# A change to a kernel

A Trainium2 kernel in Tile. Each change is traced through the code before it is run; then its result is given, and at the end why.

## The inputs

From the reference program:

~~~python
kernel_name = 'mk_flamingo_gated_d1_seqx_r2_437b8b'
~~~

The reference program's inputs, by name, type and shape:

~~~text
x: float32 [8, 1024, 512]
ctx_768: float32 [8, 1024, 384]
g_xattn: float32 [1]
g_ffn: float32 [1]
L0_xattn_Wq: float32 [512, 512]
L0_xattn_Wk: float32 [384, 512]
L0_xattn_Wv: float32 [384, 512]
L0_xattn_Wo: float32 [512, 512]
L0_xattn_bo: float32 [512]
L0_ffn_Wq: float32 [512, 512]
L0_ffn_bq: float32 [512]
L0_ffn_Wk: float32 [512, 512]
L0_ffn_bk: float32 [512]
L0_ffn_Wv: float32 [512, 512]
L0_ffn_bv: float32 [512]
L0_ffn_Wp: float32 [512, 512]
L0_ffn_bp: float32 [512]
L0_ffn_Wr: float32 [15, 512]
L0_ffn_br: float32 [15]
L0_ffn_Ws: float32 [2, 512]
L0_ffn_bs: float32 [2]
L0_ffn_temperature: float32 [16, 1, 1]
L0_ffn_query_embedding: float32 [16, 1, 32]
~~~

## The kernel

This version passes the check below. Lines that stand in the diff are not repeated here, as marked.

~~~python
import math
from contextlib import ExitStack
import concourse.bass as bass
import concourse.tile as tile
from concourse import mybir
from concourse.bass import ts
from concourse.masks import make_identity
from concourse._compat import with_exitstack
F32 = mybir.dt.float32
BF16 = mybir.dt.bfloat16
AF = mybir.ActivationFunctionType
ALU = mybir.AluOpType
AX = mybir.AxisListType
P = 128
EPS = 1e-5
@with_exitstack
def tile_gated_block(
    ctx: ExitStack,
    tc: tile.TileContext,
    x: bass.AP,
    cT: bass.AP,
    g1: bass.AP,
    g2: bass.AP,
    wq1: bass.AP,
    wk1: bass.AP,
    wv1: bass.AP,
    wo1: bass.AP,
    bo1: bass.AP,
    wq2: bass.AP,
    bq2: bass.AP,
    wk2: bass.AP,
    bk2: bass.AP,
    wv2: bass.AP,
    bv2: bass.AP,
    wp2: bass.AP,
    bp2: bass.AP,
    wr2: bass.AP,
    br2: bass.AP,
    ws2: bass.AP,
    bs2: bass.AP,
    temp: bass.AP,
    qemb: bass.AP,
    out: bass.AP,
):
    nc = tc.nc
    B, N, D = x.shape
    DC = cT.shape[1]
    NT = N // P
    ND = D // P
    NDC = DC // P
    H = 512
    NH = N // H
    NQ = NT // NH
    HD1, HD2 = 64, 32
    NS = ws2.shape[1]
# ... lines 56 to 69 stand in the diff
        xt = xpool.tile([P, D], F32, tag=tag, name=f"{tag}_{b}_{t}", bufs=bufs)
        nc.sync.dma_start(out=xt, in_=x[b, ts(t, P), :])
        return xt
    def load_ctx(b):
        ct = big.tile([P, NDC, N], F32, tag="ctx", name=f"ctx_{b}")
        nc.sync.dma_start(out=ct, in_=cT[b].rearrange("(c p) n -> p c n", p=P))
        return ct
    def load_w(ap, name):
        k, m = ap.shape
        w = wpool.tile([P, k // P, m], F32, tag="wbig", name=name)
        nc.sync.dma_start(out=w, in_=ap.rearrange("(c p) m -> p c m", p=P))
        return w
    def load_wc(ap, c, name):
        w = wpool.tile([P, ap.shape[0] // P, P], F32, tag="wc", name=name, bufs=4)
        nc.sync.dma_start(out=w, in_=ap[:, ts(c, P)].rearrange("(c p) m -> p c m", p=P))
        return w
    wg2_sb = const.tile([P, ND, NG], F32, tag="wg2", name="wg2_sb")
    nc.gpsimd.dma_start(out=wg2_sb[:, :, 0:NS], in_=ws2.rearrange("(c p) m -> p c m", p=P))
    nc.gpsimd.dma_start(out=wg2_sb[:, :, NS:NG], in_=wr2.rearrange("(c p) m -> p c m", p=P))
    def load_row(ap, name):
        r = const.tile([P, ap.shape[0]], F32, tag=name, name=name)
        nc.scalar.dma_start(out=r, in_=ap.partition_broadcast(P))
        return r
    bo_b = load_row(bo1, "bo_b")
    bv_b = load_row(bv2, "bv_b")
    bp_b = load_row(bp2, "bp_b")
    bg_b = const.tile([P, NG], F32, tag="bg_b", name="bg_b")
    nc.scalar.dma_start(out=bg_b[:, 0:NS], in_=bs2.partition_broadcast(P))
    nc.scalar.dma_start(out=bg_b[:, NS:NG], in_=br2.partition_broadcast(P))
    tg1 = load_row(g1, "tg1")
    tg2 = load_row(g2, "tg2")
    def load_cols(ap, name):
        c = const.tile([P, ND], F32, tag=name, name=name)
        nc.scalar.dma_start(out=c, in_=ap.rearrange("(c p) -> p c", p=P))
        return c
    bq_c = load_cols(bq2, "bq_c")
    bk_c = load_cols(bk2, "bk_c")
    qe_c = load_cols(qemb, "qe_c")
    sp_c = const.tile([P, ND], F32, tag="sp_c", name="sp_c")
    for j in range(P // HD2):
        nc.scalar.dma_start(
            out=sp_c[ts(j, HD2), :],
            in_=temp.rearrange("(c j) -> j c", j=P // HD2)[j].partition_broadcast(HD2),
        )
    eps_c = const.tile([P, 1], F32, tag="eps_c", name="eps_c")
    nc.vector.memset(eps_c, EPS)
    ident = const.tile([P, P], F32, tag="ident", name="ident")
    make_identity(nc, ident)
    ones = const.tile([P, HD1], F32, tag="ones", name="ones")
    nc.gpsimd.memset(ones, 1.0)
    ones_b = const.tile([P, P], BF16, tag="ones_b", name="ones_b")
    nc.gpsimd.memset(ones_b, 1.0)
    hsum = const.tile([P, P], F32, tag="hsum", name="hsum")
    nc.vector.memset(hsum, 0.0)
    for j in range(P // HD2):
        nc.vector.memset(hsum[ts(j, HD2), ts(j, HD2)], 1.0)
    nc.scalar.activation(tg1, tg1, AF.Tanh)
    nc.scalar.activation(tg2, tg2, AF.Tanh)
    nc.scalar.preload_act_table_set("natural_log_exp_and_others")
    nc.vector.tensor_scalar_mul(bo_b, bo_b, tg1)
    nc.vector.tensor_scalar_mul(bp_b, bp_b, tg2)
    with tc.tile_pool(name="sp", bufs=1) as spp:
        u = spp.tile([P, ND], F32, tag="u", name="sp_u")
        z = spp.tile([P, ND], F32, tag="z", name="sp_z")
        z2 = spp.tile([P, ND], F32, tag="z2", name="sp_z2")
        acc = spp.tile([P, ND], F32, tag="acc", name="sp_acc")
        nc.vector.tensor_scalar_mul(u, sp_c, -1.0)
        nc.vector.tensor_tensor(u, u, sp_c, ALU.min)
        nc.scalar.activation(u, u, AF.Exp)
        nc.vector.tensor_scalar_add(z, u, 2.0)
        nc.vector.reciprocal(z, z)
        nc.vector.tensor_tensor(z, z, u, ALU.mult)
        nc.vector.tensor_tensor(z2, z, z, ALU.mult)
        nc.vector.memset(acc, 1.0 / 19.0)
        for n in range(17, 0, -2):
            nc.vector.tensor_tensor(acc, acc, z2, ALU.mult)
            nc.vector.tensor_scalar_add(acc, acc, 1.0 / n)
        nc.vector.tensor_tensor(acc, acc, z, ALU.mult)
        nc.vector.tensor_scalar(sp_c, sp_c, 0.0, None, ALU.max)
        nc.vector.scalar_tensor_tensor(sp_c, acc, 2.0, sp_c, ALU.mult, ALU.add)
        nc.vector.tensor_scalar_mul(sp_c, sp_c, 1.0 / math.sqrt(HD2))
    def norm(xt, key):
        st = small.tile([P, 6], F32, tag="st", name=f"st_{key}", bufs=2)
        mv = small.tile([P, 2], F32, tag="mv", name=f"mv_{key}", bufs=2)
        rs = small.tile([P, 1], F32, tag="rs", name=f"rs_{key}", bufs=2)
        xn = work.tile([P, D], F32, tag="wa", name=f"xn_{key}", bufs=3)
        nc.vector.bn_stats(st, xt)
        nc.vector.bn_aggr(mv, st)
        nc.scalar.activation(rs, mv[:, 1:2], AF.Ln, bias=eps_c)
        nc.scalar.activation(rs, rs, AF.Exp, scale=-0.5)
        nc.vector.tensor_scalar(xn, xt, mv[:, 0:1], rs, ALU.subtract, ALU.mult)
        return xn
    def transposed(xn, yT, t, key):
        pt = ps_gen.tile([P, ND, P], F32, tag="gen", name=f"pt_{key}_{t}")
# ... lines 164 to 178 stand in the diff
            self.key = f"{kind}_{b}_{c}"
            self.width = HD1 if kind == 1 else HD2
# ... lines 181 to 186 stand in the diff
            self.wq = load_wc(wq, self.c, f"wq_{self.key}")
            self.wk = load_wc(wk, self.c, f"wk_{self.key}")
        def project(self, st):
            self.q = qk.tile([P, N], F32, tag="q", name=f"q_{self.key}", bufs=3)
            self.k = qk.tile([P, N], F32, tag="k", name=f"k_{self.key}", bufs=3)
            self.qb = qk.tile([P, N], BF16, tag="qb", name=f"qb_{self.key}")
            self.kb = qk.tile([P, N], BF16, tag="kb", name=f"kb_{self.key}")
            c, key, yT = self.c, self.key, st.yT
            src, nk = (st.ct, NDC) if self.kind == 1 else (yT, ND)
            for h in range(NH):
                ps = gen(f"pq_{key}_{h}")
                yield from product(
                    ps, lambda k: self.wq[:, k, :], lambda k, h=h: yT[:, k, ts(h, H)], ND
                )
                if self.kind == 1:
                    nc.scalar.mul(self.q[:, ts(h, H)], ps, HD1**-0.5)
                else:
                    q = work.tile([P, H], F32, tag="qq", name=f"qq_{key}_{h}", bufs=1)
# ... lines 205 to 211 stand in the diff
                )
                if self.kind == 1:
                    nc.scalar.copy(self.k[:, ts(h, H)], ps)
                else:
# ... lines 216 to 222 stand in the diff
                    nc.scalar.activation(rn, pn, AF.Ln)
                    nc.scalar.activation(rn, rn, AF.Exp, scale=-0.5)
                    nc.gpsimd.tensor_tensor(q, q, rn, ALU.mult)
                    nc.vector.tensor_scalar(
                        self.q[:, ts(h, H)],
                        q,
                        qe_c[:, c : c + 1],
                        sp_c[:, c : c + 1],
# ... lines 231 to 245 stand in the diff
                    for i in range(nh):
                        ps = gen(f"pm_{key}_{i}_{c}_{kh}")
                        nc.tensor.matmul(
                            ps,
                            lhsT=self.qb[ts(i, width), ts(c, P)],
                            rhs=self.kb[ts(i, width), ts(kh, H)],
                            start=True,
                            stop=True,
# ... lines 254 to 271 stand in the diff
            return self.nh // 2 * NT * NH + 1
# ... lines 273 to 279 stand in the diff
            parts = [(i, kk) for kk in range(self.nk) for i in range(nh)]
            for m in range(2):
# ... lines 282 to 295 stand in the diff
                nc.scalar.activation(e[u], pss[u], AF.Exp)
            self.e[step] = e
            if kind == 1:
                both = [(0, *e)]
            elif s % 2:
# ... lines 301 to 313 stand in the diff
            for kk in range(self.nk):
                kc = s * self.nk + kk
                for i in range(self.nh):
                    j = kk * self.nh + i
                    nc.tensor.matmul(
                        self.av[ts(i, width), :],
                        lhsT=st.v[:, kc, ts(self.c * self.nh + i, width)],
                        rhs=e[j // 2][:, j % 2, :],
# ... lines 322 to 431 stand in the diff
                ch.st = st
# ... lines 433 to 448 stand in the diff
            yield from product(
# ... lines 450 to 461 stand in the diff
    def new_hT(st, kind):
        st.hT = [
            big.tile([P, ND, H], F32, tag="hT", name=f"h{kind}T_{st.b}_{h}", bufs=NH)
# ... lines 465 to 483 stand in the diff
                lg[:, :, 0:NS], lg[:, :, 0:NS], ms.to_broadcast([P, NQ, NS]), ALU.subtract
            )
            m1 = m8[:, :, 0:1]
            nc.vector.tensor_tensor(
                lg[:, :, NS:NG], lg[:, :, NS:NG], m1.to_broadcast([P, NQ, NR]), ALU.subtract
            )
            top = small.tile([P, NQ, 3], F32, tag="top", name=f"top_{b}_{h}")
# ... lines 491 to 498 stand in the diff
            nc.vector.reciprocal(den, den)
            sw = lg[:, :, 0:NS]
            nc.vector.tensor_tensor(sw, sw, den[:, :, 0:1].to_broadcast([P, NQ, NS]), ALU.mult)
            rt = small.tile([P, NQ, 1], F32, tag="rt", name=f"rt_{b}_{h}")
            nc.vector.tensor_reduce(rt, top, AX.X, ALU.add)
            nc.vector.tensor_tensor(rt, rt, den[:, :, 1:2], ALU.mult)
            nc.vector.tensor_tensor(rt, rt, sw[:, :, 1:2], ALU.mult)
            nc.vector.tensor_scalar_mul(rt, rt, 6.0)
            sh = small.tile([P, NQ, 1], F32, tag="sg", name=f"sg_{b}_{h}")
            nc.vector.tensor_reduce(sh, sw, AX.X, ALU.add)
# ... lines 509 to 527 stand in the diff
            ps = gen(f"po1_{b}_{t}")
            for _ in out_project(ps, st.hT, wo, t):
# ... lines 530 to 633 stand in the diff
      "L0_ffn_Wp": (1, 0), "L0_ffn_Wr": (1, 0), "L0_ffn_Ws": (1, 0)}
_FLAT = ("L0_ffn_temperature", "L0_ffn_query_embedding")
_INS = [
    "x", "ctx_768", "g_xattn", "g_ffn",
    "L0_xattn_Wq", "L0_xattn_Wk", "L0_xattn_Wv", "L0_xattn_Wo", "L0_xattn_bo",
    "L0_ffn_Wq", "L0_ffn_bq", "L0_ffn_Wk", "L0_ffn_bk", "L0_ffn_Wv", "L0_ffn_bv",
    "L0_ffn_Wp", "L0_ffn_bp", "L0_ffn_Wr", "L0_ffn_br", "L0_ffn_Ws", "L0_ffn_bs",
    "L0_ffn_temperature", "L0_ffn_query_embedding",
]
def kernel(**inputs):
    import numpy as _np
    import concourse.bacc as _bacc
    from concourse.bass_utils import run_bass_kernel_spmd as _run
    nc = _bacc.Bacc("TRN2", target_bir_lowering=False, num_devices=1)
    arrays, args = {}, []
    for name in _INS:
        a = _np.asarray(inputs[name])
        if name in _T:
            a = a.transpose(_T[name])
        if name in _FLAT:
            a = a.reshape(-1)
        a = _np.ascontiguousarray(a)
        arrays[f"in_{name}"] = a
        args.append(nc.dram_tensor(f"in_{name}", a.shape, mybir.dt.from_np(a.dtype), kind="ExternalInput").ap())
    shape = tuple(_np.asarray(inputs["x"]).shape)
    args.append(nc.dram_tensor("out_0", shape, F32, kind="ExternalOutput").ap())
    with tile.TileContext(nc) as tc:
        tile_gated_block(tc, *args)
    r = _run(nc, [arrays], core_ids=[0])
    return r.results[0]["out_0"]
~~~

## The check

Each version is built for the chip and then run in the instruction-level simulator with its race detector on. The run must end, and the outputs must be finite and agree with the reference within bounds. A version can fail by a data race, a semaphore race, a deadlock, NaN or inf, wrong values, a read of memory that it has not written, or a refusal by the build. The simulator fills memory that was never written with NaN and refuses most reads of bytes that still belong to an earlier tile. Tile gives a tile its slot at its first write; tiles of one tag take their slots in the order in which the code first writes them, while other ready work may be reordered; a deadlock over slots is found when the kernel is built. The race detector takes semaphore waits and drains, with what follows from them, as order. Queue order serves between TensorE's matmuls and transposes, except in the row-tile case below; on another engine it does not order a compute instruction's write after an earlier compute instruction's read, whatever the distance. It also counts as data races, when nothing orders them, two engines on one PSUM bank and 32-partition quadrant, reads included; two matmuls from different row tiles of one tiling mode into one bank and quadrant; and two Pool instructions in which different Q7 cores both read or both write the same 16 partitions, the cores being counted from each operand's start partition. A wait on an engine's compute instruction covers its earlier compute instructions. Most reads of SBUF or PSUM bytes last written under another tensor's name are refused, padding included.

## Change 1, to the kernel above

~~~diff
--- before.py
+++ after.py
@@ -56,14 +56,14 @@
     NR = wr2.shape[1]
     NG = NS + NR
     const = ctx.enter_context(tc.tile_pool(name="const", bufs=1))
-    wpool = ctx.enter_context(tc.tile_pool(name="wpool", bufs=2))
+    wpool = ctx.enter_context(tc.tile_pool(name="wpool", bufs=1))
     xpool = ctx.enter_context(tc.tile_pool(name="xpool", bufs=8))
     big = ctx.enter_context(tc.tile_pool(name="big", bufs=1))
     qk = ctx.enter_context(tc.tile_pool(name="qk", bufs=2))
     epool = ctx.enter_context(tc.tile_pool(name="epool", bufs=5))
     work = ctx.enter_context(tc.tile_pool(name="work", bufs=2))
     small = ctx.enter_context(tc.tile_pool(name="small", bufs=1))
-    ps_gen = ctx.enter_context(tc.tile_pool(name="ps_gen", bufs=2, space=bass.MemoryType.PSUM))
+    ps_gen = ctx.enter_context(tc.tile_pool(name="ps_gen", bufs=3, space=bass.MemoryType.PSUM))
     ps_sc = ctx.enter_context(tc.tile_pool(name="ps_sc", bufs=2, space=bass.MemoryType.PSUM))
     ps_av = ctx.enter_context(tc.tile_pool(name="ps_av", bufs=1, space=bass.MemoryType.PSUM))
     def load_x(b, t, tag, bufs):
@@ -164,15 +164,23 @@
         for c in range(ND):
             nc.tensor.transpose(pt[:, c, :], xn[:, ts(c, P)], ident)
         nc.scalar.copy(yT[:, :, ts(t, P)], pt)
+        pe(TR)
+    at = {"PE": 0.0, "DVE": 0.0, "POOL": 0.0}
+    MM, PAIR, TR, SUM, EXP = 920, 310, 700, 970, 2100
+    half = [False]
+    def pe(ns):
+        at["PE"] += ns
+    def dve(ns):
+        at["DVE"] = max(at["DVE"], at["PE"]) + ns
     def product(ps, lhsT, rhs, nk):
         for k in range(nk):
             nc.tensor.matmul(ps, lhsT=lhsT(k), rhs=rhs(k), start=(k == 0), stop=(k == nk - 1))
+            pe(MM)
             half[0] = k + 1 < nk
             if half[0]:
-                yield MM
+                yield
     def gen(name):
         return ps_gen.tile([P, H], F32, tag="gen", name=name)
-    MM = 920
     class Chunk:
         def __init__(self, kind, b, c):
             self.kind, self.b, self.c = kind, b, c
@@ -181,6 +189,7 @@
             self.nh = P // self.width
             self.nk = 4 // self.nh
             self.ns = NT // self.nk
+            self.SC = 2150 if kind == 1 else 1100
             self.steps = [(h, s) for h in range(NH) for s in range(self.ns)]
         def loads(self):
             wk, wq = (wk1, wq1) if self.kind == 1 else (wk2, wq2)
@@ -205,7 +214,7 @@
                     rn = work.tile([P, H], F32, tag="rn", name=f"rn_{key}_{h}", bufs=1)
                     nc.scalar.activation(q, ps, AF.Identity, bias=bq_c[:, c : c + 1])
                     nc.gpsimd.tensor_tensor(rn, q, q, ALU.mult)
-                yield MM
+                yield
                 ps = gen(f"pk_{key}_{h}")
                 yield from product(
                     ps, lambda k: self.wk[:, k, :], lambda k, h=h: src[:, k, ts(h, H)], nk
@@ -216,7 +225,7 @@
                     nc.scalar.activation(
                         self.k[:, ts(h, H)], ps, AF.Identity, bias=bk_c[:, c : c + 1]
                     )
-                yield MM
+                yield
                 if self.kind == 2:
                     pn = gen(f"pn_{key}_{h}")
                     nc.tensor.matmul(pn, lhsT=hsum, rhs=rn, start=True, stop=True)
@@ -231,15 +240,14 @@
                         ALU.add,
                         ALU.mult,
                     )
-                    busy(650)
-                    yield MM
+                    pe(MM)
+                    dve(950)
+                    yield
             nc.gpsimd.tensor_copy(self.kb, self.k)
             nc.gpsimd.tensor_copy(self.qb, self.q)
         def maxima(self):
             nh, width, key = self.nh, self.width, self.key
             self.sh = qk.tile([P, N], BF16, tag="sh", name=f"sh_{key}")
-            if self.kind == 1:
-                nc.gpsimd.memset(self.sh, 0.0)
             mx = small.tile([P, nh * NT, NH], F32, tag="mx", name=f"mx_{key}")
             for c in range(NT):
                 for kh in range(NH):
@@ -254,18 +262,21 @@
                         )
                         nc.vector.tensor_reduce(mx[:, i * NT + c, kh : kh + 1], ps, AX.X, ALU.max)
                         if i % 2:
+                            pe(PAIR)
+                            dve(2 * 690)
                             yield
             nm = small.tile([P, nh * NT], F32, tag="nm", name=f"nm_{key}")
             nc.vector.tensor_reduce(nm, mx, AX.X, ALU.max, negate=True)
+            dve(200)
             yield
             pr = ps_gen.tile([nh * NT, P], F32, tag="gen", name=f"pr_{key}")
             nc.tensor.transpose(pr, nm, ident)
             rows = small.tile([nh * NT, P], BF16, tag="rows", name=f"rows_{key}")
             nc.scalar.copy(rows, pr)
-            for i in range(nh):
+            for r in range(0, P, HD2):
                 nc.sync.dma_start(
-                    out=self.sh[i * width : i * width + 1, :].rearrange("o (c q) -> o c q", c=NT),
-                    in_=rows[ts(i, NT), :],
+                    out=self.sh[r : r + 1, :].rearrange("o (c q) -> o c q", c=NT),
+                    in_=rows[ts(r // width, NT), :],
                 )
         @property
         def pairs(self):
@@ -273,7 +284,6 @@
         def score(self, step):
             h, s = step
             kind, nh, width, key = self.kind, self.nh, self.width, self.key
-            keep(1 if kind == 1 else 2 - 2 * (s % 2))
             pss = [
                 ps_sc.tile([P, 2, H], F32, tag="sc", name=f"sc_{key}_{h}_{s}_{u}") for u in range(2)
             ]
@@ -282,14 +292,15 @@
                 for j, (i, kk) in enumerate(parts):
                     r, kc = i * width, s * self.nk + kk
                     if m == 0:
-                        rows = slice(r, r + (width if kind == 1 else 1))
-                        lhsT, rhs = ones_b[rows, :], self.sh[rows, ts(h, H)]
+                        r += kk * HD2
+                        lhsT, rhs = ones_b[r : r + 1, :], self.sh[r : r + 1, ts(h, H)]
                     else:
                         rows = slice(r, r + width)
                         lhsT, rhs = self.k[rows, ts(kc, P)], self.q[rows, ts(h, H)]
                     nc.tensor.matmul(
                         pss[j // 2][:, j % 2, :], lhsT=lhsT, rhs=rhs, start=(m == 0), stop=(m == 1)
                     )
+            pe(self.SC)
             e = []
             for u in range(2):
                 e.append(epool.tile([P, 2, H], F32, tag="e", name=f"e_{key}_{h}_{s}_{u}"))
@@ -301,13 +312,43 @@
                 both = [(u, self.e[h, s - 1][u], e[u]) for u in range(2)]
             else:
                 both = []
+            room(len(both))
             for u, one, two in both:
-                a = epool.tile([P, 2, H], F32, tag="a", name=f"a_{key}_{h}_{s}_{u}", bufs=2)
+                a = epool.tile([P, 2, H], F32, tag="a", name=f"a_{key}_{h}_{s}_{u}", bufs=4)
                 nc.gpsimd.tensor_tensor(a, one, two, ALU.add)
-                adds.append((self, h, s + 1 == self.nh // 2, s + 1 == self.ns, u, a))
-        def value(self, step, st):
+                at["POOL"] = max(at["POOL"], at["PE"] + EXP) + 2350
+                last = u + 1 == len(both)
+                later.append((at["POOL"], self.add, h, s + 1 == self.ns, u, a, last))
+        def add(self, h, end, u, a, last):
+            acc = self.acc.setdefault((h, u), a)
+            if acc is not a:
+                nc.vector.tensor_tensor(acc, acc, a, ALU.add)
+                dve(1130)
+                live[0] -= 1
+            if end and last:
+                later.append((at["DVE"], self.summed, h))
+        def summed(self, h):
+            ps = gen(f"sum_{self.key}_{h}")
+            for u in range(self.nh // 2):
+                acc = self.acc.pop((h, u))
+                live[0] -= 1
+                for j in range(2):
+                    nc.tensor.matmul(
+                        ps[ts(2 * u + j, self.width), :],
+                        lhsT=ones[:, 0 : self.width],
+                        rhs=acc[:, j, :],
+                        start=True,
+                        stop=True,
+                    )
+            pe(SUM)
+            r = work.tile([P, H], F32, tag="r", name=f"r_{self.key}_{h}", bufs=1)
+            nc.scalar.activation(r, ps, AF.Ln)
+            nc.scalar.activation(r, r, AF.Exp, scale=-1.0)
+            hT = self.st.hT[h][:, self.c, :]
+            nc.gpsimd.tensor_tensor(hT, hT, r, ALU.mult)
+        def value(self, step):
             h, s = step
-            width = self.width
+            width, st = self.width, self.st
             if s == 0:
                 self.av = ps_av.tile([P, H], F32, tag="av", name=f"av_{self.key}_{h}")
             e = self.e[step]
@@ -322,110 +363,106 @@
                         start=(kc == 0),
                         stop=(kc == NT - 1),
                     )
+                pe(950)
+                if kk + 1 < self.nk:
+                    yield
             if s == self.ns - 1:
                 nc.scalar.copy(st.hT[h][:, self.c, :], self.av)
             if s % 2 or self.kind == 1:
                 self.e.pop(step)
                 self.e.pop((h, s - 1), None)
-    adds = []
-    owes = [0.0]
-    half = [False]
-    def busy(ns):
-        owes[0] += ns
-    def summed():
-        ch, h, start, stop, u, a = adds.pop(0)
-        if start and u == 0:
-            ch.sum = ps_av.tile([P, H], F32, tag="sum", name=f"sum_{ch.key}_{h}")
-        for j in range(2):
-            nc.tensor.matmul(
-                ch.sum[ts(2 * u + j, ch.width), :],
-                lhsT=ones[:, 0 : ch.width],
-                rhs=a[:, j, :],
-                start=start,
-                stop=stop,
-            )
-        if stop and (ch.kind == 1 or u == 1):
-            r = work.tile([P, H], F32, tag="r", name=f"r_{ch.key}_{h}", bufs=1)
-            nc.scalar.activation(r, ch.sum, AF.Ln)
-            nc.scalar.activation(r, r, AF.Exp, scale=-1.0)
-            hT = ch.st.hT[h][:, ch.c, :]
-            nc.gpsimd.tensor_tensor(hT, hT, r, ALU.mult)
-    def keep(n):
-        while len(adds) > n:
-            summed()
+            yield
+        def attention(self, after, first):
+            if first:
+                self.begun()
+                yield
+            for m, step in enumerate(self.steps):
+                if m + 1 < len(self.steps):
+                    self.score(self.steps[m + 1])
+                    yield
+                elif after:
+                    yield "ready"
+                    after.begun()
+                    yield
+                yield from self.value(step)
+        def begun(self):
+            self.e, self.acc = {}, {}
+            self.score(self.steps[0])
+    later = []
+    live = [0]
+    def due(ns):
+        while later and later[0][0] <= ns:
+            _, emit, *args = later.pop(0)
+            emit(*args)
+    def room(n):
+        while live[0] > 4 - n:
+            _, emit, *args = later.pop(0)
+            emit(*args)
+        live[0] += n
     class State:
         pass
     def run(g, ns):
-        took = 0
-        while g and took < ns:
-            got = next(g[0], "end")
-            if got == "end":
+        end = at["PE"] + ns
+        while g and at["PE"] < end:
+            if next(g[0], "end") == "end":
                 g.pop(0)
-            else:
-                took += got
-        return took
     def closed(g):
-        took = 0
         while half[0]:
-            took += next(g[0])
-        return took
-    def attend(ch, after, st, first, fillers, cost, maxima):
-        n = len(ch.steps)
+            next(g[0])
+    def attend(ch, after, first, fillers, cost, maxima):
         mx = maxima.maxima() if maxima else None
         pairs = maxima.pairs if maxima else 0
-        owes[0] = 0.0
-        PAIR = 1400
-        credit, grant = 0.0, (pairs * PAIR + cost[1]) / (n - 1)
-        owed, each = 0.0, cost[0] / (n - 0.5)
-        def pair(k):
-            nonlocal credit, mx, owed
-            credit -= owes[0]
-            owes[0] = 0.0
-            while k > 0 and credit >= PAIR * 0.5 and mx is not None:
-                owed -= closed(fillers)
-                if next(mx, "end") == "end":
-                    mx = None
-                credit -= PAIR
-                k -= 1
-        if first:
-            ch.e = {}
-            ch.score(ch.steps[0])
-        for m, step in enumerate(ch.steps):
-            credit += grant
-            pair(1)
-            if m + 1 < n:
-                ch.score(ch.steps[m + 1])
-            else:
-                while mx is not None:
-                    credit = PAIR
-                    pair(1)
-                run(fillers, 1e9)
-                if after:
-                    after.e = {}
-                    after.score(after.steps[0])
-            pair(1)
-            ch.value(step, st)
-            if ch.kind == 2 and step[1] % 2:
-                keep(1)
-            pair(1)
-            if m + 1 < n:
-                owed += each
-                owed -= run(fillers, owed)
-            pair(1)
+        done, filled, attended = 0, 0.0, 0.0
+        total = len(ch.steps) * (ch.SC + 950 * ch.nk)
+        def pair():
+            nonlocal mx, done, filled
+            was = at["PE"]
+            closed(fillers)
+            filled += at["PE"] - was
+            done += 1
+            if next(mx, "end") == "end":
+                mx = None
+        def fill():
+            nonlocal filled
+            was = at["PE"]
+            run(fillers, 1)
+            filled += at["PE"] - was
+        was = at["PE"]
+        for got in ch.attention(after, first):
+            attended += at["PE"] - was
+            share = attended / total
+            while True:
+                due(at["PE"])
+                if mx and done < pairs * min(1, 1.2 * share) and at["DVE"] <= at["PE"] + 200:
+                    pair()
+                elif fillers and filled < cost * 1.1 * share:
+                    fill()
+                else:
+                    break
+            while got == "ready" and (mx or fillers):
+                due(at["PE"])
+                if mx and (not fillers or at["DVE"] <= at["PE"] + 200):
+                    pair()
+                else:
+                    fill()
+            was = at["PE"]
+        run(fillers, 1e9)
     def ln1(st):
         st.yT = big.tile([P, ND, N], F32, tag="yT", name=f"y1T_{st.b}")
-        for t in range(NT):
-            xn = norm(st.xs.pop(0), f"1_{st.b}_{t}")
-            if t + 2 < NT:
-                st.xs.append(load_x(st.b, t + 2, "xs", 2))
-            busy(2200)
-            yield 0
-            transposed(xn, st.yT, t, f"1_{st.b}")
-            yield 1000
+        xns = []
+        for t in range(NT + 1):
+            if t < NT:
+                xns.append(norm(st.xs.pop(0), f"1_{st.b}_{t}"))
+                dve(2200)
+                if t + 2 < NT:
+                    st.xs.append(load_x(st.b, t + 2, "xs", 2))
+                yield
+            if t > 0:
+                transposed(xns.pop(0), st.yT, t - 1, f"1_{st.b}")
+                yield
     def begin(b):
         st = State()
         st.b = b
-        st.xs = [load_x(b, t, "xs", 2) for t in range(2)]
         st.chunks = {kind: [Chunk(kind, b, c) for c in range(ND)] for kind in (1, 2)}
         for chunks in st.chunks.values():
             for ch in chunks:
@@ -433,16 +470,19 @@
         return st
     def new_v(st, kind):
         return big.tile([P, NT, D], F32, tag="v", name=f"v{kind}_{st.b}", bufs=2)
+    def fetch(st, ap, name):
+        st.w = load_w(ap, f"{name}_{st.b}")
+        yield
     def v1(st):
-        w = load_w(wv1, f"wv1_{st.b}")
         st.v1 = new_v(st, 1)
+        w = st.w
         for t in range(NT):
             ps = gen(f"pv1_{st.b}_{t}")
             yield from product(
                 ps, lambda k, t=t: st.ct[:, k, ts(t, P)], lambda k: w[:, k, :], NDC
             )
             nc.scalar.copy(st.v1[:, t, :], ps)
-            yield MM
+            yield
     def v2(st):
         for t in range(NT):
             ps = gen(f"pv2_{st.b}_{t}")
@@ -450,12 +490,13 @@
                 ps, lambda k, t=t: st.yT[:, k, ts(t, P)], lambda k: st.wv[:, k, :], ND
             )
             nc.vector.tensor_tensor(st.v2[:, t, :], ps, bv_b, ALU.add)
-            yield MM
+            dve(750)
+            yield
     def residual(st):
         st.x = [load_x(st.b, t, "x", 8) for t in range(NT)]
         for t in range(NT):
             nc.gpsimd.tensor_tensor(st.x[t], st.x[t], bo_b, ALU.add)
-            yield 300
+            yield
     def out_project(ps, hT, w, t):
         part = hT[t // NQ]
         return product(ps, lambda k: part[:, k, ts(t % NQ, P)], lambda k: w[:, k, :], ND)
@@ -465,19 +506,25 @@
             for h in range(NH)
         ]
     def finish(st):
-        b, hT = st.b, st.hT
-        w = load_w(wp2, f"wp2_{b}")
+        b, hT, w = st.b, st.hT, st.w
         for h in range(NH):
             lg = small.tile([P, NQ, NG], F32, tag="lg", name=f"lg_{b}_{h}")
             m8 = small.tile([P, NQ, 8], F32, tag="m8", name=f"m8_{b}_{h}")
             for t in range(NQ):
                 ps = ps_gen.tile([P, NG], F32, tag="gen", name=f"pg_{b}_{h}_{t}")
-                for _ in out_project(ps, hT, wg2_sb, h * NQ + t):
-                    pass
+                for k in range(ND):
+                    nc.tensor.matmul(
+                        ps,
+                        lhsT=hT[h][:, k, ts(t, P)],
+                        rhs=wg2_sb[:, k, :],
+                        start=(k == 0),
+                        stop=(k == ND - 1),
+                    )
                 nc.vector.tensor_tensor(lg[:, t, :], ps, bg_b, ALU.add)
                 nc.vector.max(m8[:, t, :], lg[:, t, NS:NG])
-                busy(360)
-                yield 1300
+                dve(360)
+                pe(1000)
+                yield
             ms = small.tile([P, NQ, 1], F32, tag="ms", name=f"ms_{b}_{h}")
             nc.vector.tensor_reduce(ms, lg[:, :, 0:NS], AX.X, ALU.max)
             nc.vector.tensor_tensor(
@@ -491,8 +538,8 @@
             nc.vector.tensor_tensor(top, m8[:, :, 0:3], m1.to_broadcast([P, NQ, 3]), ALU.subtract)
             nc.scalar.activation(lg, lg, AF.Exp)
             nc.scalar.activation(top, top, AF.Exp)
-            busy(900)
-            yield 0
+            dve(900)
+            yield
             den = small.tile([P, NQ, 2], F32, tag="den", name=f"den_{b}_{h}")
             nc.vector.tensor_reduce(den[:, :, 0:1], lg[:, :, 0:NS], AX.X, ALU.add)
             nc.vector.tensor_reduce(den[:, :, 1:2], lg[:, :, NS:NG], AX.X, ALU.add)
@@ -509,19 +556,19 @@
             nc.vector.tensor_tensor(sh, sh, sw[:, :, 0:1], ALU.mult)
             nc.vector.scalar_tensor_tensor(rt, sh, 2.0, rt, ALU.mult, ALU.add)
             nc.vector.tensor_scalar_mul(rt, rt, tg2)
-            busy(2600)
-            yield 0
+            dve(2600)
+            yield
             for t in range(NQ):
                 ps = gen(f"po2_{b}_{h}_{t}")
                 yield from out_project(ps, hT, w, h * NQ + t)
                 x1 = st.x[h * NQ + t]
                 nc.vector.scalar_tensor_tensor(x1, ps, rt[:, t, :], x1, ALU.mult, ALU.add)
                 nc.sync.dma_start(out=out[b, ts(h * NQ + t, P), :], in_=x1)
-                busy(750)
-                yield MM
-    def between(st):
+                dve(750)
+                yield
+    def between(st, nxt):
         b = st.b
-        wo = load_w(wo1, f"wo1_{b}")
+        wo = st.w
         st.yT = big.tile([P, ND, N], F32, tag="yT", name=f"y2T_{b}")
         xns = {}
         def output(t):
@@ -530,104 +577,97 @@
                 pass
             nc.vector.scalar_tensor_tensor(st.x[t], ps, tg1, st.x[t], ALU.mult, ALU.add)
             xns[t] = norm(st.x[t], f"2_{b}_{t}")
+            dve(3000)
         def turn(t):
             transposed(xns.pop(t), st.yT, t, f"2_{b}")
             nc.gpsimd.tensor_tensor(st.x[t], st.x[t], bp_b, ALU.add)
-        output(0)
-        output(1)
-        keep(0)
-        for t in range(2, NT):
+        one, two = st.chunks[2][0:2]
+        one.loads()
+        two.loads()
+        for t in range(NT):
             output(t)
-            turn(t - 2)
+            due(at["PE"] if t + 1 < NQ else 1e12)
+            if t > 1:
+                turn(t - 2)
         st.wv = load_w(wv2, f"wv2_{b}")
         st.v2 = new_v(st, 2)
-        one, two = st.chunks[2][0:2]
-        fill = [v2(st)]
-        one.loads()
-        g = [one.project(st)]
-        run(g, 3 * MM)
+        fill = [one.project(st)]
+        run(fill, 3 * MM)
         turn(NT - 2)
         turn(NT - 1)
-        run(g, 1e9)
-        run(fill, 8 * MM)
-        two.loads()
-        fill.append(two.project(st))
+        run(fill, 1e9)
+        fill = [v2(st), two.project(st)]
+        if nxt:
+            fill = [fill[0], fetch(nxt, wv1, "wv1"), fill[1], v1(nxt)]
+        run(fill, 2 * MM)
         closed(fill)
-        for _ in one.maxima():
-            run(fill, 1300)
-            closed(fill)
+        pace(one.maxima(), fill)
         run(fill, 1e9)
         new_hT(st, 2)
+    def pace(mx, fill):
+        for _ in mx:
+            closed(fill)
+            while fill and at["DVE"] > at["PE"] + 100:
+                run(fill, 1)
+            closed(fill)
     ET = mybir.EngineType
     ctx.enter_context(tc.manual_schedule(engines={ET.PE, ET.Activation, ET.DVE, ET.Pool}))
     st = begin(0)
+    st.xs = [load_x(0, t, "xs", 2) for t in range(2)]
     st.ct = load_ctx(0)
+    st.w = load_w(wv1, "wv1_0")
+    one = st.chunks[1]
+    one[0].loads()
+    one[1].loads()
     fill = [v1(st)]
     run(fill, 6 * MM)
     for _ in ln1(st):
         pass
-    for ch in st.chunks[1][0:2]:
-        ch.loads()
-    run([st.chunks[1][0].project(st)], 1e9)
-    fill.append(st.chunks[1][1].project(st))
-    run(fill, 6 * MM)
+    run([one[0].project(st)], 1e9)
+    fill.append(one[1].project(st))
+    run(fill, 4 * MM)
     closed(fill)
-    for _ in st.chunks[1][0].maxima():
-        run(fill, 1300)
-        closed(fill)
+    pace(one[0].maxima(), fill)
     run(fill, 1e9)
     prev = None
     for b in range(B):
+        nxt = begin(b + 1) if b + 1 < B else None
         st.v = st.v1
         new_hT(st, 1)
         one, two = st.chunks[1], st.chunks[2]
         one[2].loads()
-        fill, pe, dve = [one[2].project(st)], 13 * MM, 0
+        fill, cost = [one[2].project(st)], 15 * MM
         if prev:
-            fill, pe, dve = [finish(prev)] + fill, pe + 44 * MM, 13_000
-        attend(one[0], one[1], st, b == 0, fill, (pe, dve), one[1])
+            fill.insert(0, finish(prev))
+            cost += 42 * MM
+        attend(one[0], one[1], b == 0, fill, cost, one[1])
         one[3].loads()
-        attend(
-            one[1], one[2], st, False, [one[3].project(st), residual(st)], (15 * MM, 0), one[2]
-        )
-        if b + 1 < B:
-            nxt = begin(b + 1)
+        st.w = load_w(wo1, f"wo1_{b}")
+        attend(one[1], one[2], False, [residual(st), one[3].project(st)], 15 * MM, one[2])
+        if nxt:
+            nxt.xs = [load_x(b + 1, t, "xs", 2) for t in range(2)]
             nxt.ct = load_ctx(b + 1)
-        attend(one[2], one[3], st, False, [], (0, 0), one[3])
-        attend(one[3], None, st, False, [], (0, 0), None)
-        between(st)
+        attend(one[2], one[3], False, [], 0, one[3])
+        attend(one[3], None, False, [], 0, None)
+        between(st, nxt)
         st.v = st.v2
         two[2].loads()
-        attend(two[0], two[1], st, True, [two[2].project(st)], (18 * MM, 3000), two[1])
+        attend(two[0], two[1], True, [two[2].project(st)], 19 * MM, two[1])
         two[3].loads()
-        attend(two[1], two[2], st, False, [two[3].project(st)], (18 * MM, 3000), two[2])
-        if b + 1 < B:
+        attend(two[1], two[2], False, [two[3].project(st)], 19 * MM, two[2])
+        st.w = load_w(wp2, f"wp2_{b}")
+        if nxt:
             one = nxt.chunks[1]
             one[0].loads()
-            attend(
-                two[2],
-                two[3],
-                st,
-                False,
-                [ln1(nxt), one[0].project(nxt)],
-                (22 * MM, 18_000),
-                two[3],
-            )
+            fill = [ln1(nxt), one[0].project(nxt)]
+            attend(two[2], two[3], False, fill, 22 * MM, two[3])
             one[1].loads()
-            attend(
-                two[3],
-                one[0],
-                st,
-                False,
-                [v1(nxt), one[1].project(nxt)],
-                (38 * MM, 0),
-                one[0],
-            )
+            attend(two[3], one[0], False, [one[1].project(nxt)], 15 * MM, one[0])
             prev, st = st, nxt
         else:
-            attend(two[2], two[3], st, False, [], (0, 0), two[3])
-            attend(two[3], None, st, False, [], (0, 0), None)
-            keep(0)
+            attend(two[2], two[3], False, [], 0, two[3])
+            attend(two[3], None, False, [], 0, None)
+            due(1e12)
             for _ in finish(st):
                 pass
 _T = {"ctx_768": (0, 2, 1), "L0_ffn_Wq": (1, 0), "L0_ffn_Wk": (1, 0), "L0_ffn_Wv": (1, 0),
~~~

### Trace

1. The hunks, in order.
- Pools: `wpool` bufs 2 to 1, `ps_gen` 2 to 3.
- Helpers: an `at` clock model (PE, DVE, POOL) replaces `owes`; `product` yields without a value.
- `Chunk`: `self.SC` is added, and `busy` becomes `pe`/`dve`.
- `maxima`: no memset of `sh`; four DMAs fill rows 0, 32, 64, 96.
- `score`: the m == 0 matmul uses one row at `r += kk * HD2`; tag `a` gets bufs=4, and adds go to `later`.
- `add`, `summed`: partial sums are added on DVE; the sum tile moves from `ps_av` tag `sum` to `ps_gen` tag `gen`.
- `value`, `attention`, `begun`, `due`, `room`, `attend`: the first two are generators, with sums emitted from `later` by the clock or, in `room`, by the live count.
- `ln1`, `begin`, `fetch`, `v1`, `finish`, `between`, `pace`, main loop: loads and fillers are reordered.

2. PSUM. `gen` is [128, 512] fp32, one bank, times 3. `sc` is [P, 2, H], two banks, times 2, so 4. `av` is 1. The `sum` tag is gone. 3 + 4 + 1 = 8 banks, exactly the eight of the Trainium skill's PSUM page. SBUF: `a` grows by two 4 KiB buffers, while `wbig` loses one (12 KiB if wv1 is six chunks of 512 fp32). That closes.

3. Does removing the memset expose unwritten `sh` rows? Kind 1: r is 0, 64, 32, 96 over (i, kk); each of those rows has a DMA, with source `rows[ts(r // width, NT)]`, heads 0, 1, 0, 1. Only `self.sh[r : r + 1, ...]` is read. Kind 2 uses r = 32i. Every read row is written.

4. Row tiles. Kind 1, j = 2: the m == 0 matmul has K = 1 at row 32, and the m == 1 matmul has K = 64 at row 0, into one bank. These are a 32-row and a 64-row tile, hence different tiling modes; the check counts different row tiles of one mode. Kind 2 keeps the same row tile for both. No collision follows from the printed rule.

5. Slots of `a`. Kind 2: s=1 gives live 2, s=3 gives 4; at s=5, `room(2)` pops four adds, returning live to 2, then 4. At the next h, s=1 pops the end adds, leaving two accumulators, and `summed` is queued ahead of the new adds. `room` never meets an empty list here, and each release is issued before the write that needs it.

6. Question: does `summed` always follow the copy it scales? It ends with `nc.gpsimd.tensor_tensor(hT, hT, r, ALU.mult)`. The writer is `nc.scalar.copy(st.hT[h][:, self.c, :], self.av)` in `value` at `s == self.ns - 1`. But `add` for the last step is queued at that step's `score`, one iteration before its `value`, and `add` queues `summed` at `at["DVE"]`. Nothing tests that `value` has run. The only ordering is the clock and the FIFO list, so the clock must be run.

7. First `attend(one[0], one[1], True, ...)`, with NT = 8, ns = 4, eight steps. total = 8·(2150 + 1900) = 32400; the fill allowance is 15·920·1.1 = 15180·share; the pair allowance is 17·1.2·share. The filler is a projection with products of 4, 6, 4, 6 matmuls. PE is counted from 0, and DVE is taken as not ahead.
- `begun`: PE 2150, add at 6600. On that start, pair (2460, DVE 3840), two fills (4300), then a pair that closes the product: PE 6450, DVE 7830, filled 3680.
- On that start, score(1): 8600, add at 13050; pair, value(0), pair: PE 11120, DVE 12500.
- On that start and with those products, score(2): 13270; the add gives DVE 14400; one fill, 14190. value(1) kk 0: 15140; the pair closes five matmuls: PE 20050, filled 9200; the add for s=2 brings DVE to 22560. kk 1: 21000.
- score(3): 23150, end add at 27600. After two pairs and value(2): PE 25670.

8. First `h` boundary. Only then does `due` emit the end add, whose `summed` (28950) sits behind 32270 in the list. value(3) reaches the copy at PE 30030, before `summed`. Here the FIFO happens to close the suspicion.

9. Second half of the chunk.
- score(5): 32180; pair, `summed(0)`, a fill, a pair closing three matmuls: PE 37450, filled 12880; the add makes DVE 39960.
- value(4): 39350. score(6): 41500, pair 41810, DVE 43190. value(5) and a pair: 44020, DVE 45400.
- score(7): 46170, end add at 50620. The add of step 6 gives DVE 47300. The allowance 15180·28600/32400 = 13400 exceeds 12880, so one fill: 47090; 47300 > 47290, so no pair yet.
- value(6) kk 0: 48040. The pair now calls `closed(fillers)`, five matmuls, and its own 310: PE 52950, DVE 54330. `due(52950)` emits the end add (50620): DVE 55460, and `later` is just `[(55460, summed, 1)]`.
- kk 1: 53900.

10. Last step, m = 7. `yield "ready"` drains the filler and three further PE-costing pairs: PE 54830, still below 55460. Then `after.begun()` issues score 0 of the next chunk, PE 56980, and yields. `due(at["PE"])` finds `summed` at 55460 at the head and emits it. Only afterwards comes `yield from self.value(step)` for step 7, with the copy into `hT[1][:, 0, :]`.

11. Consequence. `hT[1]` comes from `new_hT(st, 1)` in batch 0. No instruction has written its chunk 0, so the Pool multiply is its first access and reads it. Dependencies follow the issued order, so no wait can make the later copy its source. The bytes are unwritten in the simulator; the later copy would also lose the division by the sum.

12. Remaining places. The single `wbig` slot: wv1, wo1, wv2, (next wv1), wp2 are each loaded after the previous one's last reader is issued or queued in `fill`. `fetch` runs behind `v2`. An open product plus a sum needs two of three `gen` slots. No earlier failure appears.

13. Forecast: the multiply on never-written `hT[1]` in the first attention chunk follows from the build-time clock on every schedule, and is met first as an unwritten read, with NaN as the alternative appearance.

Verdict before the run: it reads memory that it has not written, or goes out of bounds (chance of passing: 9 in 100).

### Result

The version read memory that it had not written, or went out of bounds.

~~~text
RuntimeError: Attempt to read data for sbuf tensor h1T_0_0_531 (id: 86) accessed memory that's uninitialized
~~~

## Trying a fix

Steps 6 and 10 found it: the refused `h1T_0_0` is `hT[1]` of step 11, allocated by `new_hT(st, 1)`. A repair must queue `summed` only once both the last add and the copy from `self.av` are issued; a tested queue entry also covers `room` and `due(1e12)`.

~~~diff
--- before.py
+++ after.py
@@ -327,5 +327,10 @@
                 live[0] -= 1
             if end and last:
+                self.join(h)
+        def join(self, h):
+            if h in self.met:
                 later.append((at["DVE"], self.summed, h))
+            else:
+                self.met.add(h)
         def summed(self, h):
             ps = gen(f"sum_{self.key}_{h}")
@@ -369,4 +374,5 @@
             if s == self.ns - 1:
                 nc.scalar.copy(st.hT[h][:, self.c, :], self.av)
+                self.join(h)
             if s % 2 or self.kind == 1:
                 self.e.pop(step)
@@ -387,5 +393,5 @@
                 yield from self.value(step)
         def begun(self):
-            self.e, self.acc = {}, {}
+            self.e, self.acc, self.met = {}, {}, set()
             self.score(self.steps[0])
     later = []
~~~

The second arrival at `join` queues `summed`, so the multiply always follows the copy in issue order. Accumulators stay live longer: kind 2 holds two until the last `value`, which precedes the next odd step's `room(2)`, and kind 1 holds one, so four `a` slots still suffice. `between` flushes with `due(1e12)` before reading `hT[1]`. The main risk is a second fault hidden behind this one, such as the row tiles in `score`. Chance of passing: 77 in 100.

The patched version passed the check.

The run confirms the order in which `summed` is queued; the patched version was not run on a chip. The patch cures the fault but holds back the sum's matmuls too. The cause's "is `hT[1]`" is false: the last index of the name is h, so `h1T_0_0` is `hT[0]`. So only step 6 found the fault; step 10 follows h 1, which is not the refused tile. Nor "must" `summed` wait whole: holding its multiply suffices. `output(0)` still reads `hT[0]` before `due(1e12)`, ordered by the clock alone.

## Why change 1 failed

The rule comes from the check, which refuses a read of unwritten memory; Tile's dependencies follow emission order, so no wait makes a later copy the source. Before the change, `keep` at the start of `score` left the last add of an `h` pending until its `value` had emitted the copy.

A chip would be harmed (not run): by the code, the late copy overwrites the product, leaving that chunk undivided by its sum.

The trace in hindsight. The forecast was right, and step 6 decided it: "Nothing tests that `value` has run." The tile was wrong: steps 11 and 13 name "never-written `hT[1]` in the first attention chunk", and the refused tile is that of h 0. Step 7's "products of 4, 6, 4, 6 matmuls" is wrong: `ctx_768` is printed as [8, 1024, 384], so `DC = cT.shape[1]` is 384 and the products are of 4, 3, 4, 3; step 2's "six chunks" is the same slip for three. With six, step 10 makes h 1 the first unwritten read, so the message speaks against six. With three, chunk 0 copies h 0 before its sum, and the figures of steps 7 to 10 after `begun` are false, DVE also being ahead at the start; a later chunk would then be the one to fail. Step 8's ordering holds under both counts. The result leaves the chunk open, and the patched version does not depend on it.

To carry over. When a change emits a consumer from a modelled clock or work list, check that some line ties it to its producer having been emitted; Tile orders only what the code writes in that order.
